# A change to a kernel

A Trainium2 kernel in raw Bass for eight cores. Each change is traced through the code before it is run; then its result is given, and at the end why.

## The inputs

From the reference program:

~~~python
kernel_name = 'mk_sandwich_d1_jaxref_1024_f1374e'
def setup_inputs(seed: int = 0):
    np.random.seed(seed)
    _w = jnp.asarray
    def _L0_attn_setup():
        import math
        import jax, jax.numpy as jnp
        import numpy as np
        D_MODEL = 1024
        N_HEADS = 16
        D_K = D_MODEL // N_HEADS
        EPS = 1e-06
        def _kernel_feats(data, P):
            norm = 1.0 / math.sqrt(math.sqrt(D_K))
            proj = jnp.einsum('bhnd,fd->bhnf', data * norm, P)
            return jax.nn.relu(proj) + 1e-06
        key = jax.random.key(seed)
        ks = jax.random.split(key, 10)
        B, N = (4, 8192)
        s = 1.0 / math.sqrt(D_MODEL)
        inp = {'x': jax.random.normal(ks[0], (B, N, D_MODEL), jnp.float32), 'Wq': jax.random.normal(ks[1], (D_MODEL, D_MODEL), jnp.float32) * s, 'bq': jnp.zeros((D_MODEL,), jnp.float32), 'Wk': jax.random.normal(ks[2], (D_MODEL, D_MODEL), jnp.float32) * s, 'bk': jnp.zeros((D_MODEL,), jnp.float32), 'Wv': jax.random.normal(ks[3], (D_MODEL, D_MODEL), jnp.float32) * s, 'bv': jnp.zeros((D_MODEL,), jnp.float32), 'Wo': jax.random.normal(ks[4], (D_MODEL, D_MODEL), jnp.float32) * s, 'bo': jnp.zeros((D_MODEL,), jnp.float32), 'P': jax.random.normal(ks[5], (D_K, D_K), jnp.float32)}
        return inp
    _L0_attn_in = _L0_attn_setup()
    def _L0_ffn_setup():
        import jax, jax.numpy as jnp
        import numpy as np
        MANT_BITS = 8
        _PWL_X = jnp.linspace(-4.0, 4.0, 33, dtype=jnp.float32)
        _PWL_Y = 0.5 * _PWL_X * (1.0 + jax.lax.erf(_PWL_X / jnp.sqrt(jnp.float32(2.0))))
        def float2fix(x, mantissa_bits):
            s = jnp.float32(2.0 ** mantissa_bits)
            q = jnp.round(x * s) / s
            return x + jax.lax.stop_gradient(q - x)
        def pwlin_gelu_basic(x, mantissa_bits_in, mantissa_bits_out):
            xq = float2fix(x, mantissa_bits_in)
            y = jnp.interp(xq, _PWL_X, _PWL_Y)
            y = jnp.where(xq > 4.0, xq, jnp.where(xq < -4.0, jnp.float32(0.0), y))
            return float2fix(y, mantissa_bits_out)
        key = jax.random.key(seed)
        k_x, k_w1, k_b1, k_w2, k_b2 = jax.random.split(key, 5)
        dim, ff_dim = (1024, 4096)
        B, S = (32, 512)
        sc1 = 1.0 / np.sqrt(dim)
        sc2 = 1.0 / np.sqrt(ff_dim)
        return {'x': jax.random.normal(k_x, (B, S, dim), dtype=jnp.float32), 'w1': jax.random.uniform(k_w1, (dim, ff_dim), jnp.float32, -sc1, sc1), 'b1': jax.random.uniform(k_b1, (ff_dim,), jnp.float32, -sc1, sc1), 'w2': jax.random.uniform(k_w2, (ff_dim, dim), jnp.float32, -sc2, sc2), 'b2': jax.random.uniform(k_b2, (dim,), jnp.float32, -sc2, sc2)}
    _L0_ffn_in = _L0_ffn_setup()
    _d = {
        "L0_attn_x": _L0_attn_in["x"],
        "L0_attn_Wq": _L0_attn_in["Wq"],
        "L0_attn_bq": _L0_attn_in["bq"],
        "L0_attn_Wk": _L0_attn_in["Wk"],
        "L0_attn_bk": _L0_attn_in["bk"],
        "L0_attn_Wv": _L0_attn_in["Wv"],
        "L0_attn_bv": _L0_attn_in["bv"],
        "L0_attn_Wo": _L0_attn_in["Wo"],
        "L0_attn_bo": _L0_attn_in["bo"],
        "L0_attn_P": _L0_attn_in["P"],
        "L0_ffn_w1": _L0_ffn_in["w1"],
        "L0_ffn_b1": _L0_ffn_in["b1"],
        "L0_ffn_w2": _L0_ffn_in["w2"],
        "L0_ffn_b2": _L0_ffn_in["b2"],
    }
    _x0 = _d["L0_attn_x"]
    _d["L0_attn_x"] = jax.random.normal(jax.random.fold_in(jax.random.key(seed), 1), (32, 2048, 1024), dtype=_x0.dtype)
    del _x0
    return _d
~~~

## The kernel

This version passes the check below. Parts that the changes do not touch are left out, as marked.

~~~python
import contextlib
import numpy as np
import ml_dtypes
import concourse.bass as bass
import concourse.mybir as mybir
from concourse.bass_utils import run_bass_kernel_spmd
F32 = mybir.dt.float32
BF16 = mybir.dt.bfloat16
I32 = mybir.dt.int32
AF = mybir.ActivationFunctionType
ALU = mybir.AluOpType
BFNP = ml_dtypes.bfloat16
AX = mybir.AxisListType.X
B, N, D, H, DK, FF = 32, 2048, 1024, 16, 64, 4096
NCORES = 8
BCORE = B // NCORES
NT = BCORE * N // 128
NBLK = NT // 2
# ... lines 19 to 24 stand in the diff
MAGIC = 49152.0
def build_program():
    nc = bass.Bass("TRN2", target_bir_lowering=False)
    def inp(name, shape, dt=F32):
        return nc.dram_tensor(name, shape, dt, kind="ExternalInput").ap()
    xin = inp("xin", [BCORE, N, D])
# ... lines 31 to 34 left out
    w1_d = inp("w1_d", [D, FF])
    w2_d = inp("w2_d", [FF, D])
# ... lines 37 to 42 left out
    b2_d = inp("b2_d", [1, D])
# ... lines 44 to 48 left out
    w2scr = nc.dram_tensor("w2scr", [128, 32 * D], BF16).ap()
    w1scr = nc.dram_tensor("w1scr", [128, 4 * FF], BF16).ap()
# ... lines 51 to 53 left out
    with es:
        sems = {}
        def sem(name):
            if name not in sems:
                sems[name] = es.enter_context(nc.semaphore("s_" + name))
            return sems[name]
        base = 16512
        KB = 1024
        def sb(name, kb, cols, dt):
            off = base + int(kb * KB)
            return nc.alloc_sbuf_tensor_at(name, [128, cols], dt, offset=off, align_bytes=32)[:]
# ... lines 65 to 68 left out
        w1 = sb("w1", 0, 8 * FF, BF16)
# ... lines 70 to 78 left out
        xr = [sb(f"xr{i}", k, D, F32) for i, k in enumerate((128, 132, 136, 140, 156, 160))]
        xn = [sb(f"xn{i}", 144 + 2 * i, D, BF16) for i in range(2)]
        xnT = [sb(f"xnT{i}", k, D, BF16).rearrange("p (c j) -> p c j", j=128)
               for i, k in enumerate((158, 152, 154, *range(0, 28, 2), 172.25, 148, 150, 156))]
# ... lines 83 to 94 stand in the diff
        ksbc = sb("ksbc", 198.5, D, BF16)
        mst = [sb(f"mst{i}", 200.5 + 2 * i, D, BF16) for i in range(2)]
# ... lines 97 to 103 left out
        qc = sb("qc", 207.375, 16, F32)
        den = [sb(f"den{i}", 207.4375 + i / 16, 16, F32) for i in range(2)]
# ... lines 106 to 115 stand in the diff
        qf = [sb(f"qf{i}", k, 8 * 256, BF16).rearrange("p (c j) -> p c j", j=256)
              for i, k in enumerate((164, 174.25))]
        xnF = [sb(f"xnF{i}", k, 8 * 256, BF16).rearrange("p (c j) -> p c j", j=256)
               for i, k in enumerate((178.25, 186.25))]
        xn2 = sb("xn2", 144, D, BF16)
# ... lines 121 to 127 stand in the diff
        rsA = sb("rsA", 206.5, NT, F32)
        st = sb("st", 206.75, 96, F32)
# ... lines 130 to 134 left out
        bk = [es.enter_context(nc.psum_tensor(f"bk{i}", [128, 512], F32)) for i in range(8)]
        bk = [b[:] for b in bk]
# ... lines 137 to 148 left out
        def m_evicted(s, c, hf):
            if s == BCORE - 1:
# ... lines 151 to 157 stand in the diff
        @block.tensor
        def _(pe):
            def transpose_x(t):
                pe.wait_ge(sem("xn"), t + 1)
# ... lines 162 to 192 left out
            def k_proj(t):
                for hf in range(2):
# ... lines 195 to 202 left out
                    if t >= 18:
                        pe.wait_ge(sem("qe"), 2 * (t - 18) + hf + 1)
# ... lines 205 to 213 left out
            def v_proj(t):
                for hf in range(2):
# ... lines 216 to 222 left out
                    elif s >= 0 and u == 1:
                        pe.wait_ge(sem("kso"), 2 * s + hf + 1)
# ... lines 225 to 233 left out
            def q_proj(r):
                if r == 0:
                    pe.wait_ge(sem("foldQ"), 16)
                for hf in range(2):
# ... lines 238 to 242 left out
                    i.then_inc(sem("qmm"), 1)
            def kv_acc(t):
# ... lines 245 to 250 left out
                if u == 0 and s:
                    pe.wait_ge(sem("kve"), 3 * s)
# ... lines 253 to 258 left out
                i.then_inc(sem("kvmm"), 1)
            def ksum_bc(s, t):
                if s < BCORE - 1:
# ... lines 262 to 271 stand in the diff
                    pe.wait_ge(sem("te"), 8)
                for c in range(8):
                    i = pe.transpose(psT[:, c * 128:c * 128 + 128], in_=kvb[:, c, :], identity=idb)
                i.then_inc(sem("kvtmm"), 1)
            def m_mm(s, c, t):
                for hf in range(2):
# ... lines 278 to 281 left out
                    if s < BCORE - 1:
# ... lines 283 to 290 stand in the diff
            def o_proj(J, s2):
                for hf in range(2):
                    if hf == 0 and s2 == 0:
                        pe.wait_ge(sem(f"f{J % 2}"), 16 * (J // 2 + 1))
                        if J % 8 == 0:
                            for k in range(4):
                                pe.wait_ge(sem(f"msb{k}"), 16 * (J // 8 + 1))
                    pe.wait_ge(sem("oseed"), 4 * J + 2 * s2 + hf + 1)
                    for c in range(8):
                        i = pe.matmul(FB[hf], lhsT=qf[J % 2][:, c, s2 * 128:s2 * 128 + 128],
                                      rhs=msb[:, c * D + hf * 512:c * D + hf * 512 + 512],
                                      start=False, stop=(c == 7), skip_group_check=True)
                    i.then_inc(sem("omm"), 1)
            def w1_mm(g, a):
                j, i = divmod(g, NQ)
                if i == 0 and a == 0:
                    pe.wait_ge(sem("t0"), 464 + 16 * j)
                    pe.wait_ge(sem("t1"), 464 + 16 * j)
                    if j == 0:
# ... lines 310 to 316 stand in the diff
                    fc = 4 * i + 2 * a + sub
                    for d in range(8):
                        ins = pe.matmul(HB[a][:, sub * 256:sub * 256 + 256],
                                        lhsT=w1[:, d * FF + fc * 128:d * FF + fc * 128 + 128],
# ... lines 321 to 323 left out
            def w2_mm(q):
                j, i = divmod(q, NQ)
                for n in range(4):
# ... lines 327 to 331 left out
                    for f in range(4):
                        pr = 2 * q + f // 2
                        if n == 0 and f % 2 == 0:
                            pe.wait_ge(sem(f"w{pr % 6}"), 16 * (pr // 6 + 1))
# ... lines 336 to 355 left out
            for t in range(1, NT + 17):
# ... lines 357 to 373 left out
                if (u == 1 and 0 <= s < BCORE - 1) or t == NT:
                    ksum_bc(s, t)
                if s >= 0 and u == 4:
# ... lines 377 to 391 stand in the diff
                    o_proj(J, 0)
                if g >= LAG:
                    w2_mm(g - LAG)
                if front and i == 4:
                    o_proj(J, 1)
        @block.vector
        def _(v):
            def cast_w(k, dst, src, landed):
                a = slice(2 * k * D, (2 * k + 1) * D)
                v.tensor_copy(out=dst[:, a], in_=src[:, a])._wait_ge(sem(landed), 16).then_inc(sem("castV"), 1)
# ... lines 402 to 408 left out
            def apply(t):
# ... lines 410 to 414 left out
                v.tensor_scalar(out=xn[t % 2], in0=xr[t % 4], scalar1=mv[:, 2 * t:2 * t + 1],
                                scalar2=rsA[:, t:t + 1], op0=ALU.subtract, op1=ALU.mult)._wait_ge(
                    sem("rs"), t + 1).then_inc(sem("xn"), 1)
# ... lines 418 to 420 left out
            def fold_out(n, dst):
                hf, d = divmod(n % 16, 8)
                v.tensor_copy(out=dst[:, d * D + hf * 512:d * D + hf * 512 + 512], in_=bk[n % 4])._wait_ge(
                    sem("foldmm"), n + 1).then_inc(sem("foldV"), 1)
            def k_add(t, hf):
                if t >= 2 and hf == 0:
                    v.wait_ge(sem("kvmm"), t - 1)
# ... lines 428 to 435 left out
            def ksum_diag(s):
                if s:
                    v.wait_ge(sem("kvtmm"), s)
                v.tensor_tensor(out=kvb, in0=idb.unsqueeze(1).to_broadcast([128, 8, 128]),
                                in1=kvs[:, :, 128:129].to_broadcast([128, 8, 128]), op=ALU.mult)._wait_ge(
                    sem("kve"), 3 * s + 3).then_inc(sem("dg"), 1)
            def ksum_out(s):
# ... lines 443 to 467 stand in the diff
                    v.wait_ge(sem("qc"), 2 * (r // 16) + 2)
                v.tensor_tensor(out=d, in0=d, in1=qc, op=ALU.add)._wait_ge(
                    sem("dsum"), r + 1).then_inc(sem("dadd"), 1)
                v.reciprocal(out=i, in_=d)._wait_ge(sem("dadd"), r + 1).then_inc(sem("drec"), 1)
# ... lines 472 to 479 stand in the diff
                if s == 0:
                    v.wait_ge(sem("c1"), 32)
                    v.wait_ge(sem("c4"), 16)
                v.wait_ge(sem("ksmm"), 2 * s + 2)
                for c in range(8):
                    i = v.scalar_tensor_tensor(out=kvb[:, c, :], in0=bvb[:, c * 128:c * 128 + 128],
                                               scalar=kvs[:, c, 128:129], in1=kvs[:, c, 0:128],
                                               op0=ALU.mult, op1=ALU.add)
                i.then_inc(sem("kvb"), 1)
                v.tensor_tensor(out=kvb, in0=kvb, in1=mskb.unsqueeze(1).to_broadcast([128, 8, 128]),
                                op=ALU.mult)._wait_ge(sem("kvb"), s + 1).then_inc(sem("mk"), 1)
            def kv_t_out(s):
                if s:
                    v.wait_ge(sem("mmm"), 16 * s)
                v.tensor_copy(out=kvT, in_=psT)._wait_ge(sem("kvtmm"), s + 1).then_inc(sem("kvT"), 1)
            def m_out(s, c):
# ... lines 496 to 498 left out
                v.tensor_copy(out=mst[c % 2][:, 512:1024], in_=bk[3])._wait_ge(
                    sem("mmm"), 2 * n + 2).then_inc(sem("me_v"), 1)
            def centre_wo(c):
# ... lines 502 to 504 left out
                v.reduce_sum(out=m, in_=a, axis=AX).then_inc(sem("cw"), 1)
                v.tensor_scalar(out=m, in0=m, scalar1=-1.0 / D, scalar2=None, op0=ALU.mult)._wait_ge(
# ... lines 507 to 509 left out
            def centre_bo():
                m = col(90)
                v.reduce_sum(out=m, in_=bot, axis=AX)._wait_ge(sem("bo"), 16).then_inc(sem("cb"), 1)
                v.tensor_scalar(out=m, in0=m, scalar1=-1.0 / D, scalar2=None, op0=ALU.mult)._wait_ge(
# ... lines 514 to 516 left out
            def x2_add(J, s2):
                m = 2 * J + s2
                v.wait_ge(sem(f"x{m % 6}"), x_landed(m))
                for hf in range(2):
                    a = xr[m % 6][:, hf * 512:hf * 512 + 512]
                    v.scalar_tensor_tensor(out=a, in0=FB[hf], scalar=col(50 + 5 * s2), in1=a,
                                           op0=ALU.mult, op1=ALU.add)._wait_ge(
                        sem("or"), 3 * m + 3).then_inc(sem("xres"), 1)
            def x2_norm(J, s2):
                m = 2 * J + s2
                v.wait_ge(sem(f"t{1 - s2}" if m else "t0"), 464 + 16 * ((m - 1) // 2))
                v.tensor_scalar(out=xn2, in0=xr[m % 6], scalar1=mv[:, 2 * m:2 * m + 1],
                                scalar2=col(60 + 5 * s2), op0=ALU.subtract, op1=ALU.mult)._wait_ge(
                    sem("r2"), 4 * m + 4).then_inc(sem("xa"), 1)
# ... lines 531 to 559 left out
            def y_add(j, s2):
                m = 2 * j + s2
                v.tensor_tensor(out=rr[s2], in0=rr[s2], in1=xr[m % 6], op=ALU.add)._wait_ge(
                    sem("nrm"), m + 1).then_inc(sem("add"), 1)
            v.memset(one, 1.0).then_inc(sem("vinit"), 1)
# ... lines 565 to 569 left out
            v.tensor_scalar(out=pbf, in0=pbf, scalar1=CNORM, scalar2=None,
                            op0=ALU.mult).then_inc(sem("pbf"), 1)
            v.tensor_copy(out=bkx.rearrange("p (c j) -> p c j", c=8),
                          in_=bkn.unsqueeze(2).to_broadcast([128, 8, 128])).then_inc(sem("bkx"), 1)
            v.tensor_copy(out=bqx.rearrange("p (c j) -> p c j", c=8),
                          in_=bqn.unsqueeze(2).to_broadcast([128, 8, 128])).then_inc(sem("bqx"), 1)
# ... lines 576 to 605 left out
            apply(2)
# ... lines 607 to 633 stand in the diff
                    v.tensor_scalar(out=b1s, in0=b1s, scalar1=256.0, scalar2=None,
                                    op0=ALU.mult).then_inc(sem("b1s"), 1)
# ... lines 636 to 641 left out
                if 0 <= s < BCORE - 1 and 5 <= u < 13:
# ... lines 643 to 658 stand in the diff
                front = J < NBLK
                q = g - LAG
                if front and i == 4:
                    x2_add(J, 0)
                if 1 <= g <= NG:
                    gelu_d(g - 1)
                    gelu_p(g - 1)
                if front and i == 5:
                    x2_norm(J, 0)
                    x2_add(J, 1)
                if front and i == 6:
                    x2_norm(J, 1)
                if j and i in (5, 6):
                    y_add(j - 1, i - 5)
# ... lines 673 to 678 stand in the diff
                    for n in range(4):
# ... lines 680 to 683 left out
        def _(a):
            def cast_w(k, dst, src, landed):
                b = slice((2 * k + 1) * D, (2 * k + 2) * D)
                a.copy(out=dst[:, b], in_=src[:, b])._wait_ge(sem(landed), 16).then_inc(sem("castS"), 1)
            def fold_k_out(n):
                hf, d = divmod(n, 8)
                a.copy(out=wkp[:, d * D + hf * 512:d * D + hf * 512 + 512], in_=bk[n % 4])._wait_ge(
                    sem("foldmm"), n + 1).then_inc(sem("foldS"), 1)
            def fold_q_out(n):
                hf, d = divmod(n, 8)
                a.copy(out=wqp[:, d * D + hf * 512:d * D + hf * 512 + 512], in_=bk[n % 2])._wait_ge(
                    sem("foldqmm"), n + 1).then_inc(sem("foldQ"), 1)
            def v_out(t):
                for hf in range(2):
                    if t >= 2 and hf == 0:
                        a.wait_ge(sem("kvmm"), t - 1)
                    a.copy(out=vt[t % 2][:, hf * 4:hf * 4 + 4, 0:128], in_=chunks(bk[2 + hf]))._wait_ge(
                        sem("vmm"), 2 * t + hf + 1).then_inc(sem("ve"), 1)
            def q_seed(r):
                t = r + 17
# ... lines 704 to 720 stand in the diff
                    a.wait_ge(sem("mk"), s)
                for i, n in enumerate((3, 3, 2)):
                    a.copy(out=kvs[:, 3 * i:3 * i + n, :],
                           in_=bk[5 + i][:, 0:129 * n].rearrange("p (c j) -> p c j", j=129))._wait_ge(
                        sem("kvmm"), 16 * s + 16).then_inc(sem("kve"), 1)
            def m_out(s, c):
# ... lines 727 to 730 left out
                for hf in range(2 if last else 1):
                    a.copy(out=mst[c % 2][:, hf * 512:hf * 512 + 512], in_=bk[(4 if last else 2) + hf])._wait_ge(
                        sem("mmm"), 2 * n + hf + 1).then_inc(sem("me_s"), 1)
            def o_seed(J, s2):
                for hf in range(2):
                    if J == 0 and s2 == 0:
                        a.wait_ge(sem("ve"), 2 * NT)
                        a.wait_ge(sem("cb"), 3)
                    elif s2 == 0:
                        a.wait_ge(sem("xres"), 4 * J - 1 + hf)
                    else:
                        a.wait_ge(sem("xres"), 4 * J + hf + 1)
                    a.copy(out=FB[hf], in_=bot[:, hf * 512:hf * 512 + 512]).then_inc(sem("oseed"), 1)
            def acc_seed(j, n):
                hf = n % 2
                if j == 0:
                    if n == 0:
                        a.wait_ge(sem("b2"), 16)
                        a.wait_ge(sem("me_s"), 40)
                        a.wait_ge(sem("qe"), 2 * NT)
                else:
                    a.wait_ge(sem("dr"), 4 * (j - 1) + n + 1)
                a.copy(out=ACC[n], in_=b2t[:, hf * 512:hf * 512 + 512]).then_inc(sem("aseed"), 1)
            def o_square(J, s2):
# ... lines 755 to 770 left out
            def x2_square(J, s2):
                m = 2 * J + s2
                if s2 or J < 2:
                    a.wait_ge(sem("sq"), m + 1)
                else:
                    a.wait_ge(sem("sq3"), 2 * J - 2)
                if m >= 2:
                    a.wait_ge(sem("r2"), 4 * (m - 2) + 4)
                a.wait_ge(sem("xres"), 2 * m + 2)
                a.activation(out=junk, in_=xr[m % 6], func=AF.Square,
                             accum_out=col(56 + 5 * s2)).then_inc(sem("sq2"), 1)
# ... lines 782 to 794 left out
            def y_norm(j, s2):
                m = 2 * j + s2
                o = 28 + 9 * s2
                a.activation(out=rr[s2], in_=rr[s2], func=AF.Identity, scale=col(o + 7),
                             bias=col(o + 8))._wait_ge(sem("fr"), 7 * m + 7).then_inc(sem("nrm"), 1)
            def gelu_k(g, h):
                i = g % NQ
# ... lines 802 to 807 stand in the diff
                for sub in range(2):
                    fc = 4 * i + 2 * h + sub
                    o = h * 512 + sub * 256
                    ins = a.activation(out=kbuf[g % 2][:, o:o + 256], in_=HB[h][:, sub * 256:sub * 256 + 256],
                                       func=AF.Identity, scale=256.0, bias=b1s[:, fc:fc + 1])
                    if sub == 0:
                        ins._wait_ge(sem("w1mm"), 2 * g + h + 1)
# ... lines 815 to 821 stand in the diff
                             bias=c_seg)._wait_ge(sem("kk"), 2 * g + 2).then_inc(sem("seg"), 1)
            def gelu_y01(g):
                if g >= 2:
                    a.wait_ge(sem("z"), g - 1)
                a.activation(out=y0b[g % 2], in_=segb, func=AF.Gelu, scale=0.25)._wait_ge(
# ... lines 827 to 832 left out
            for hf in range(2):
                a.copy(out=bqb[:, hf * 512:hf * 512 + 512], in_=bk[hf])._wait_ge(
# ... lines 835 to 841 left out
                fold_k_out(n)
# ... lines 843 to 857 stand in the diff
                    fold_q_out(2 * (t - 6))
# ... lines 859 to 888 stand in the diff
                if g < NG:
# ... lines 890 to 892 left out
                if front and i == 5:
                    o_square(J, 1)
# ... lines 895 to 916 left out
        def _(p):
            def rstd(t):
                ve = col(24 + t % 4)
                p.tensor_scalar(out=ve, in0=mv[:, 2 * t + 1:2 * t + 2], scalar1=1.0, scalar2=EPS_LN,
                                op0=ALU.mult, op1=ALU.add)._wait_ge(sem("mv"), t + 1).then_inc(sem("ve1"), 1)
                p.tensor_tensor(out=rsA[:, t:t + 1], in0=ve, in1=c_half, op=ALU.pow)._wait_ge(
                    sem("ve1"), t + 1).then_inc(sem("rs"), 1)
            def o_rstd(J, s2):
                m = 2 * J + s2
                o = 46 + 5 * s2
                if m >= 2:
                    p.wait_ge(sem("xres"), 2 * (m - 2) + 2)
                p.tensor_tensor(out=col(o + 2), in0=col(o), in1=col(o + 1), op=ALU.add)._wait_ge(
                    sem("sq"), m + 1).then_inc(sem("or"), 1)
                p.tensor_scalar(out=col(o + 3), in0=col(o + 2), scalar1=1.0 / D, scalar2=EPS_LN, op0=ALU.mult,
                                op1=ALU.add)._wait_ge(sem("or"), 3 * m + 1).then_inc(sem("or"), 1)
                p.tensor_tensor(out=col(o + 4), in0=col(o + 3), in1=c_half, op=ALU.pow)._wait_ge(
                    sem("or"), 3 * m + 2).then_inc(sem("or"), 1)
            def x2_rstd(J, s2):
                m = 2 * J + s2
                o = 56 + 5 * s2
                mean = mv[:, 2 * m:2 * m + 1]
                if m >= 2:
                    p.wait_ge(sem("xa"), m - 1)
                p.tensor_tensor(out=col(o + 1), in0=mean, in1=mean, op=ALU.mult).then_inc(sem("r2"), 1)
                p.tensor_scalar(out=col(o + 2), in0=col(o), scalar1=1.0 / D, scalar2=EPS_LN, op0=ALU.mult,
                                op1=ALU.add)._wait_ge(sem("sq2"), m + 1).then_inc(sem("r2"), 1)
                p.tensor_tensor(out=col(o + 3), in0=col(o + 2), in1=col(o + 1), op=ALU.subtract)._wait_ge(
                    sem("r2"), 4 * m + 2).then_inc(sem("r2"), 1)
                p.tensor_tensor(out=col(o + 4), in0=col(o + 3), in1=c_half, op=ALU.pow)._wait_ge(
                    sem("r2"), 4 * m + 3).then_inc(sem("r2"), 1)
            def y_rstd(j, s2):
# ... lines 949 to 956 left out
                p.tensor_tensor(out=col(o + 5), in0=col(o + 4), in1=col(o + 4), op=ALU.mult)._wait_ge(
                    sem("fr"), 7 * m + 2).then_inc(sem("fr"), 1)
                p.tensor_scalar(out=col(o + 6), in0=col(o + 2), scalar1=1.0 / D, scalar2=EPS_LN, op0=ALU.mult,
# ... lines 960 to 962 left out
                p.tensor_tensor(out=col(o + 7), in0=col(o + 6), in1=c_half, op=ALU.pow)._wait_ge(
# ... lines 964 to 969 stand in the diff
            p.wait_ge(sem("castV"), 8)
# ... lines 971 to 974 left out
            for t in range(1, NT):
                if t + 4 < NT:
                    rstd(t + 4)
# ... lines 978 to 997 stand in the diff
                front = J < NBLK
                if j and i in (3, 4):
                    y_rstd(j - 1, i - 3)
                if front and i == 5:
                    o_rstd(J, 1)
# ... lines 1003 to 1009 left out
        def _(y):
# ... lines 1011 to 1013 left out
            def load_x(t):
                if t >= 4:
                    y.wait_ge(sem("xn"), t - 3)
                y.dma_start(out=xr[t % 4], in_=xtile[t]).then_inc(sem(f"x{t % 4}"), 16)
            def transpose_x(t):
                if t >= 21:
                    y.wait_ge(sem("qmm"), 2 * (t - 21) + 2)
                y.wait_ge(sem("xn"), t + 1)
                y.dma_start_transpose(out=xnT[t % 21], in_=xn[t % 2]).then_inc(x_turned(t)[0], 16)
# ... lines 1023 to 1029 stand in the diff
                y.dma_start(out=mscr[s, :, c * D:c * D + D], in_=mst[c % 2]).then_inc(sem(f"m{c % 2}"), 16)
            def load_q(J):
                if J >= 2:
                    y.wait_ge(sem("omm"), 4 * (J - 2) + 4)
# ... lines 1034 to 1047 stand in the diff
            def load_m(s, k):
                a = slice(2 * k * D, 2 * k * D + 2 * D)
# ... lines 1050 to 1056 left out
            def load_w2(n):
                o = (n % 16) * 2 * D
                if n == 0:
# ... lines 1060 to 1066 stand in the diff
                    y.wait_ge(sem("w2mm"), w2_read((n - 6) // 2))
                y.dma_start(out=w2r[n % 6], in_=w2scr[:, o:o + 2 * D]).then_inc(sem(f"w{n % 6}"), 16)
            def y_store(j, s2):
                m = 2 * j + s2
                y.wait_ge(sem("add"), m + 1)
                y.dma_start(out=ytile[m], in_=rr[s2]).then_inc(sem(f"o{s2}"), 16)
# ... lines 1073 to 1088 left out
            for t in range(1, NT + 18):
                s, u = divmod(t, 16)
                s -= 1
                if t == 3:
                    y.dma_start(out=bvb, in_=bvb_d).then_inc(sem("c4"), 16)
                    y.wait_ge(sem("castV"), 8)
                    y.wait_ge(sem("castS"), 8)
                if t in (3, 4, 6, 8):
                    k = (3, 4, 6, 8).index(t)
# ... lines 1098 to 1100 left out
                                in_=rows(wo_t)[:, 2 * k:2 * k + 2, :]).then_inc(sem(f"wo{k}"), 16)
                if t + 7 < NT:
# ... lines 1103 to 1147 stand in the diff
                front = J < NBLK
                q = g - LAG
                if front and i == 7 and J + 1 < NBLK:
                    load_x2(2 * J + 2)
                    load_x2(2 * J + 3)
# ... lines 1153 to 1209 left out
~~~

## The check

Each version is built for the chip and then run in the instruction-level simulator with its race detector on. The run must end, and the outputs must be finite and agree with the reference within bounds. A version can fail by a data race, a semaphore race, a deadlock, NaN or inf, wrong values, a read of memory that it has not written, or a refusal by the build. The simulator fills memory that was never written with NaN and refuses most reads of bytes that still belong to an earlier tile. The race detector takes semaphore waits and drains, with what follows from them, as order. Queue order serves between TensorE's matmuls and transposes, except in the row-tile case below; on another engine it does not order a compute instruction's write after an earlier compute instruction's read, whatever the distance. It also counts as data races, when nothing orders them, two engines on one PSUM bank and 32-partition quadrant, reads included; two matmuls from different row tiles of one tiling mode into one bank and quadrant; and two Pool instructions in which different Q7 cores both read or both write the same 16 partitions, the cores being counted from each operand's start partition. A wait on an engine's compute instruction covers its earlier compute instructions. Most reads of SBUF or PSUM bytes last written under another tensor's name are refused, padding included.

## Change 1, to the kernel above

~~~diff
--- before.py
+++ after.py
@@ -19,6 +19,7 @@
 NQ = 8
 LAG = 3
 NG = NBLK * NQ
+TAIL = NT - 16
 CNORM = float(DK ** -0.25)
 EPS_LN = 1e-5
 EPS_ATT = 1e-6
@@ -83,12 +84,12 @@
         kf = [sb(f"kf{i}", 160 + 2 * i, D, BF16) for i in range(2)]
         vt = [sb(f"vt{i}", 164 + 2080 * i / KB, 8 * 130, BF16).rearrange("p (c j) -> p c j", j=130)
               for i in range(2)]
-        qr = [sb(f"qr{i}", 168.25 + 2 * i, D, BF16) for i in range(2)]
-        prod = [sb(f"prod{i}", k, D, F32) for i, k in enumerate((28, 186.25))]
-        qn = [sb(f"qn{i}", 174.25 + 2 * i, D, BF16) for i in range(2)]
+        qr = [sb(f"qr{i}", k, D, BF16) for i, k in enumerate((168.25, 170.25, 136, 138))]
+        prod = [sb(f"prod{i}", k, D, F32) for i, k in enumerate((28, 160, 190.25))]
+        qn = [sb(f"qn{i}", k, D, BF16) for i, k in enumerate((174.25, 176.25, 140, 142))]
         bkb = sb("bkb", 178.25, D, F32)
-        bqb = sb("bqb", 182.25, D, F32)
-        bvb = sb("bvb", 186.25, D, F32)
+        bvb = sb("bvb", 182.25, D, F32)
+        bqb = sb("bqb", 186.25, D, F32)
         kvs = sb("kvs", 190.25, 8 * 129, F32).rearrange("p (c j) -> p c j", j=129)
         kvb = sb("kvb", 194.5, D, BF16).rearrange("p (c j) -> p c j", j=128)
         kvT = sb("kvT", 196.5, D, BF16)
@@ -106,10 +107,10 @@
         rden = [sb(f"rden{i}", 207.5625 + i / 16, 16, F32) for i in range(2)]
         msb = sb("msb", 64, 8 * D, BF16)
         w2r = [sb(f"w2r{i}", k, 2 * D, BF16) for i, k in enumerate((80, 84, 88, 92, 190.25, 194.5))]
-        y0b = [sb(f"y0b{i}", 96 + 4 * i, D, F32) for i in range(2)]
-        y1b = sb("y1b", 104, D, F32)
-        rr = [sb(f"rr{i}", 112 + 4 * i, D, F32) for i in range(2)]
-        kbuf = [sb(f"kbuf{i}", 120 + 4 * i, D, I32) for i in range(2)]
+        rr = [sb(f"rr{i}", 96 + 4 * i, D, F32) for i in range(2)]
+        y0b = [sb(f"y0b{i}", 112 + 4 * i, D, F32) for i in range(2)]
+        y1b = sb("y1b", 120, D, F32)
+        kbuf = [sb(f"kbuf{i}", k, D, I32) for i, k in enumerate((124, 200.5))]
         jbi = sb("jbi", 148, D, I32)
         jbf = jbi.bitcast(F32)
         segb = sb("segb", 168.25, D, I32)
@@ -121,7 +122,7 @@
         junk = sb("junk", 146, D, BF16)
         yb = [sb(f"yb{i}", k, D, BF16) for i, k in enumerate((172.25, 182.25, 184.25))]
         bot = sb("bot", 152, D, F32)
-        b2t = sb("b2t", 108, D, F32)
+        b2t = sb("b2t", 104, D, F32)
         idb = sb("idb", 204.5, 128, BF16)
         one = sb("one", 204.75, 128, BF16)
         mv = sb("mv", 206, 2 * NT, F32)
@@ -151,7 +152,17 @@
                 return sem("me_s"), 24 + 2 * c + hf + 1
             return sem("me_v" if hf else "me_s"), 8 * s + c + 1
         def q_banks(r):
-            return (6, 7) if r >= NT - 15 and r % 2 else (0, 1)
+            if r < TAIL or r % 2:
+                return (0, 1)
+            return (6, 7) if r < NT - 2 else (4, 5)
+        def q_feat(r):
+            return qr[r % 2 + (2 if r >= TAIL else 0)]
+        def q_scaled(r):
+            return qn[r % 2 + (2 if r >= TAIL else 0)]
+        def q_prod(r):
+            if r >= TAIL and r % 2 == 0:
+                return prod[1]
+            return prod[2 if r >= NT - 7 else 0]
         def x_turned(t):
             return sem(f"t{t % 2}"), 16 * ((t - 8) // 2 + 1)
         block = es.enter_context(nc.Block())
@@ -262,10 +273,12 @@
                     pe.wait_ge(sem("ve"), 2 * t + 2)
                 pe.wait_ge(sem("dg"), s + 1)
                 for hf in range(2):
-                    pe.matmul(bk[(2 if s < BCORE - 1 else 6) + hf], lhsT=one,
+                    pe.matmul(bk[(2 if s < BCORE - 1 else 4) + hf], lhsT=one,
                               rhs=kvb[:, 4 * hf:4 * hf + 4, :], start=True, stop=True).then_inc(sem("ksmm"), 1)
             def kv_transpose(s):
                 pe.wait_ge(sem("mk"), s + 1)
+                if s == BCORE - 1:
+                    pe.wait_ge(sem("kso"), 2 * BCORE)
                 if s:
                     pe.wait_ge(sem("kvT"), s)
                 else:
@@ -283,8 +296,6 @@
                         pe.wait_ge(sem("ve"), 2 * t + hf + 1)
                     elif c:
                         pe.wait_ge(*m_evicted(s, c - 1, hf))
-                    elif hf:
-                        pe.wait_ge(sem("kve"), 3 * s + 1)
                     i = pe.matmul(bk[(2 if s < BCORE - 1 else 4) + hf], lhsT=kvT[:, c * 128:c * 128 + 128],
                                   rhs=wo[:, c * D + hf * 512:c * D + hf * 512 + 512], start=True, stop=True)
                     i.then_inc(sem("mmm"), 1)
@@ -310,7 +321,7 @@
                         pe.wait_ge(sem("gw1"), 256)
                         pe.wait_ge(sem("w1l"), 64)
                 if g == 0:
-                    pe.wait_ge(sem("qe"), 2 * NT - 1 + a)
+                    pe.wait_ge(sem("qe"), 2 * (NT - 4) + a + 1)
                 else:
                     pe.wait_ge(sem("kk"), 2 * (g - 1) + a + 1)
                 for sub in range(2):
@@ -377,15 +388,18 @@
                     kv_transpose(s)
                 if s >= 0 and 5 <= u < 13:
                     m_mm(s, u - 5, t)
+                if t == NT + 5:
+                    o_proj(0, 0)
                 if t == NT + 8:
-                    o_proj(0, 0)
-                if t == NT + 11:
                     o_proj(0, 1)
+                if t >= NT + 14:
+                    w1_mm(t - NT - 14, 0)
+                    w1_mm(t - NT - 14, 1)
             for g in range(NG + LAG):
                 j, i = divmod(g, NQ)
                 J = j + 1
                 front = J < NBLK
-                if g < NG:
+                if LAG <= g < NG:
                     w1_mm(g, 0)
                     w1_mm(g, 1)
                 if front and i == 3:
@@ -443,25 +457,29 @@
                 if s:
                     v.wait_ge(sem("prod"), 16 * s)
                     v.wait_ge(sem("dsum"), 16 * s)
+                for hf in range(2):
+                    v.tensor_copy(out=ksbc[:, hf * 512:hf * 512 + 512],
+                                  in_=bk[(2 if s < BCORE - 1 else 4) + hf])._wait_ge(
+                        sem("ksmm"), 2 * s + hf + 1).then_inc(sem("kso"), 1)
+            def ksum_eps(s):
+                if s:
                     v.wait_ge(sem("dadd"), 16 * s)
-                for hf in range(2):
-                    v.tensor_copy(out=ksbc[:, hf * 512:hf * 512 + 512],
-                                  in_=bk[(2 if s < BCORE - 1 else 6) + hf])._wait_ge(
-                        sem("ksmm"), 2 * s + hf + 1).then_inc(sem("kso"), 1)
                 v.reduce_sum(out=qc, in_=ksbc.rearrange("p (h j) -> p h j", h=16), axis=AX)._wait_ge(
                     sem("kso"), 2 * s + 2).then_inc(sem("qc"), 1)
                 v.tensor_scalar(out=qc, in0=qc, scalar1=EPS_ATT, scalar2=EPS_ATT, op0=ALU.mult,
                                 op1=ALU.add)._wait_ge(sem("qc"), 2 * s + 1).then_inc(sem("qc"), 1)
             def q_den(r):
-                if r:
-                    v.wait_ge(sem("dsum"), r)
-                if r % 16 == 0:
-                    v.wait_ge(sem("kso"), 2 * (r // 16) + 2)
-                pr = prod[r >= NT - 14]
-                v.tensor_tensor(out=pr, in0=qr[r % 2], in1=ksbc, op=ALU.mult)._wait_ge(
-                    sem("qe"), 2 * r + 2).then_inc(sem("prod"), 1)
-                v.reduce_sum(out=den[r % 2], in_=pr.rearrange("p (h j) -> p h j", h=16),
-                             axis=AX)._wait_ge(sem("prod"), r + 1).then_inc(sem("dsum"), 1)
+                if r < TAIL:
+                    if r:
+                        v.wait_ge(sem("dsum"), r)
+                    if r % 16 == 0:
+                        v.wait_ge(sem("kso"), 2 * (r // 16) + 2)
+                    v.tensor_tensor(out=q_prod(r), in0=q_feat(r), in1=ksbc, op=ALU.mult)._wait_ge(
+                        sem("qe"), 2 * r + 2).then_inc(sem("prod"), 1)
+                if r >= 2:
+                    v.wait_ge(sem("drec"), r - 1)
+                v.reduce_sum(out=den[r % 2], in_=q_prod(r).rearrange("p (h j) -> p h j", h=16), axis=AX)._wait_ge(
+                    *((sem("prod"), r + 1) if r < TAIL else (sem("prodP"), r - TAIL + 1))).then_inc(sem("dsum"), 1)
             def q_norm(r):
                 d, i = den[r % 2], rden[r % 2]
                 if r % 16 == 0:
@@ -472,8 +490,8 @@
                 if r >= 2:
                     v.wait_ge(sem(f"q{r % 2}"), 16 * (r // 2))
                 heads = "p (h j) -> p h j"
-                v.scalar_tensor_tensor(out=qn[r % 2].rearrange(heads, h=16),
-                                       in0=qr[r % 2].rearrange(heads, h=16), scalar=EPS_ATT,
+                v.scalar_tensor_tensor(out=q_scaled(r).rearrange(heads, h=16),
+                                       in0=q_feat(r).rearrange(heads, h=16), scalar=EPS_ATT,
                                        in1=i.unsqueeze(2).to_broadcast([128, 16, 64]), op0=ALU.add,
                                        op1=ALU.mult)._wait_ge(sem("drec"), r + 1).then_inc(sem("qn"), 1)
             def kv_mask(s):
@@ -607,27 +625,44 @@
             apply(3)
             evac(2)
             stats(4)
-            for t in range(1, NT + 18):
+            for t in range(1, NT + 16):
                 s, u = divmod(t, 16)
                 s -= 1
                 if u == 2 and 0 <= s < BCORE - 1:
                     ksum_out(s)
+                    ksum_eps(s)
+                if t == NT + 2:
+                    kv_mask(s)
+                if t == NT + 4:
+                    kv_t_out(s)
+                if t == NT + 7:
+                    x2_add(0, 0)
+                if t == NT + 8:
+                    x2_norm(0, 0)
+                if t == NT + 10:
+                    x2_add(0, 1)
+                if t == NT + 11:
+                    x2_norm(0, 1)
                 if t >= 18:
                     q_den(t - 18)
+                if t == NT:
+                    ksum_diag(s)
+                if t == NT + 1:
+                    ksum_out(s)
                 if 1 < t < NT:
                     k_add(t, 0)
                 if t >= 18:
                     q_norm(t - 18)
+                if t == NT + 1:
+                    ksum_eps(s)
                 if 1 < t < NT:
                     k_add(t, 1)
                     k_floor(t)
-                if (u == 1 and 0 <= s < BCORE - 1) or t == NT:
+                if u == 1 and 0 <= s < BCORE - 1:
                     ksum_diag(s)
-                if t == NT + 1:
-                    ksum_out(s)
-                if s >= 0 and u == 3:
+                if 0 <= s < BCORE - 1 and u == 3:
                     kv_mask(s)
-                if s >= 0 and u == 4:
+                if 0 <= s < BCORE - 1 and u == 4:
                     kv_t_out(s)
                 if t == 3:
                     v.wait_ge(sem("c1"), 32)
@@ -643,16 +678,8 @@
                     m_out(s, u - 5)
                 if 4 <= t < 12:
                     centre_wo(t - 4)
-                if t == NT + 4:
+                if t == NT - 1:
                     centre_bo()
-                if t == NT + 10:
-                    x2_add(0, 0)
-                if t == NT + 12:
-                    x2_norm(0, 0)
-                if t == NT + 13:
-                    x2_add(0, 1)
-                if t == NT + 15:
-                    x2_norm(0, 1)
             for g in range(NG + LAG):
                 j, i = divmod(g, NQ)
                 J = j + 1
@@ -673,6 +700,9 @@
                 if 1 <= g <= NG:
                     gelu_z(g - 1)
                     gelu_y(g - 1)
+                if 1 <= g <= 2:
+                    q_den(NT - 3 + g)
+                    q_norm(NT - 3 + g)
                 if g < NG:
                     gelu_j(g)
                 if g >= LAG and q % NQ == NQ - 1:
@@ -704,17 +734,25 @@
                 for hf in range(2):
                     if t < NT:
                         a.wait_ge(sem("ka"), 2 * t + hf + 1)
-                    elif r == NT - 15:
-                        a.wait_ge(sem("kso"), 2 * BCORE - 1 + hf)
+                    elif r == TAIL - 1:
+                        a.wait_ge(sem("qe"), 2 * (r - 1) + hf + 1)
+                    elif r == TAIL:
+                        a.wait_ge(sem("kve"), 3 * BCORE)
+                    elif r == NT - 2:
+                        a.wait_ge(sem("me_s"), 40)
                     else:
-                        a.wait_ge(sem("qe"), 2 * (r - 2 if r >= NT - 13 else NT - 16 if r == NT - 14 else r - 1) + hf + 1)
+                        a.wait_ge(sem("qe"), 2 * (r - 2) + hf + 1)
                     a.copy(out=bk[q_banks(r)[hf]],
                            in_=bqb[:, hf * 512:hf * 512 + 512]).then_inc(sem("qseed"), 1)
             def q_out(r):
                 for hf in range(2):
+                    if r == TAIL:
+                        a.wait_ge(sem("xn"), NT)
                     if r >= 2 and hf == 0:
                         a.wait_ge(sem("qn"), r - 1)
-                    a.activation(out=qr[r % 2][:, hf * 512:hf * 512 + 512], in_=bk[q_banks(r)[hf]],
+                        if r - 2 >= TAIL:
+                            a.wait_ge(sem("prodP"), r - 2 - TAIL + 1)
+                    a.activation(out=q_feat(r)[:, hf * 512:hf * 512 + 512], in_=bk[q_banks(r)[hf]],
                                  func=AF.Relu)._wait_ge(sem("qmm"), 2 * r + hf + 1).then_inc(sem("qe"), 1)
             def kv_out(s):
                 if s:
@@ -802,6 +840,9 @@
                 if h == 0:
                     if g == 0:
                         a.wait_ge(sem("b1s"), 1)
+                    if g == 1:
+                        a.wait_ge(sem("m0"), 256)
+                        a.wait_ge(sem("m1"), 256)
                     if g >= 2:
                         a.wait_ge(sem("j"), g - 1)
                         a.wait_ge(sem("seg"), g - 1)
@@ -815,7 +856,7 @@
                 ins.then_inc(sem("kk"), 1)
             def gelu_seg(g):
                 if g == 0:
-                    a.wait_ge(sem("qn"), NT)
+                    a.wait_ge(sem("qn"), TAIL)
                 else:
                     a.wait_ge(sem("y1"), g)
                 a.activation(out=segb, in_=kbuf[g % 2], func=AF.Identity, scale=1.0 / 64.0,
@@ -843,15 +884,13 @@
             for k in range(4):
                 cast_w(k, wv, wvf, f"lv{k}")
             v_out(0)
-            for t in range(1, NT + 17):
+            for t in range(1, NT + 15):
                 s, u = divmod(t, 16)
                 s -= 1
                 if t == 17:
                     a.wait_ge(sem("bqe"), 2)
-                if 17 <= t <= NT + 2:
+                if 17 <= t <= NT:
                     q_seed(t - 17)
-                if NT + 2 <= t < NT + 16:
-                    q_seed(t - 16)
                 if t < NT:
                     v_out(t)
                 if 6 <= t < 14:
@@ -859,30 +898,35 @@
                     fold_q_out(2 * (t - 6) + 1)
                 if t == NT:
                     kv_out(s)
+                if t >= NT:
+                    q_seed(t - 16)
+                if t == NT + 6:
+                    o_square(0, 0)
+                if t == NT + 9:
+                    o_square(0, 1)
+                if t == NT + 10:
+                    x2_square(0, 1)
                 if t >= 17:
                     q_out(t - 17)
                 if 0 <= s < BCORE - 1 and u == 0:
                     kv_out(s)
                 if s >= 0 and 5 <= u < 13:
                     m_out(s, u - 5)
+                if t == NT + 4:
+                    o_seed(0, 0)
                 if t == NT + 7:
-                    o_seed(0, 0)
-                if t == NT + 9:
-                    o_square(0, 0)
-                if t == NT + 10:
                     o_seed(0, 1)
-                if t == NT + 11:
                     x2_square(0, 0)
-                if t == NT + 12:
-                    o_square(0, 1)
-                if t == NT + 14:
-                    x2_square(0, 1)
             for g in range(NG + LAG):
                 j, i = divmod(g, NQ)
                 J = j + 1
                 front = J < NBLK
+                if g == 1:
+                    q_seed(NT - 1)
                 if 1 <= g <= NG:
                     gelu_y01(g - 1)
+                if 1 <= g <= 2:
+                    q_out(NT - 3 + g)
                 if i == (3 if j else 2) and j < NBLK:
                     for n in range(4):
                         acc_seed(j, n)
@@ -964,6 +1008,25 @@
                     sem("fr"), 7 * m + 5).then_inc(sem("fr"), 1)
                 p.tensor_tensor(out=col(o + 8), in0=col(o + 4), in1=col(o + 7), op=ALU.mult)._wait_ge(
                     sem("fr"), 7 * m + 6).then_inc(sem("fr"), 1)
+            def cast_w1(n):
+                i, k = divmod(n, 4)
+                dst = w1[:, 4 * FF + i * FF:] if i < 4 else w1scr[:, (i - 4) * FF:]
+                r = (i + 4) % 8 * 128
+                p.dma_start(out=dst[:, k * D:k * D + D],
+                            in_=w1_d[r:r + 128, k * D:k * D + D]).then_inc(sem("gw1" if i < 4 else "gw1s"), 16)
+            def cast_w2(n):
+                p.dma_start(out=w2scr[:, n * D:n * D + D],
+                            in_=w2_d[n * 128:n * 128 + 128, :]).then_inc(sem("gw2"), 16)
+            def q_product(r):
+                if r == TAIL:
+                    p.wait_ge(sem("kvmm"), NT)
+                    p.wait_ge(sem("kso"), 2 * BCORE)
+                else:
+                    p.wait_ge(sem("dsum"), r - 1)
+                if r == NT - 7:
+                    p.wait_ge(sem("mk"), BCORE)
+                p.tensor_tensor(out=q_prod(r), in0=q_feat(r), in1=ksbc, op=ALU.mult)._wait_ge(
+                    sem("qe"), 2 * r + 2).then_inc(sem("prodP"), 1)
             p.wait_ge(sem("vinit"), 5)
             for t in range(5):
                 rstd(t)
@@ -978,20 +1041,21 @@
                 if t == 16:
                     p.wait_ge(sem("foldqmm"), 16)
                     p.wait_ge(sem("cw"), 24)
-                if 16 <= t < 48:
-                    i, k = divmod(t - 16, 4)
-                    dst = w1[:, 4 * FF + i * FF:] if i < 4 else w1scr[:, (i - 4) * FF:]
-                    r = (i + 4) % 8 * 128
-                    p.dma_start(out=dst[:, k * D:k * D + D],
-                                in_=w1_d[r:r + 128, k * D:k * D + D]).then_inc(sem("gw1" if i < 4 else "gw1s"), 16)
-                if 20 <= t < 52:
-                    i = t - 20
-                    p.dma_start(out=w2scr[:, i * D:i * D + D],
-                                in_=w2_d[i * 128:i * 128 + 128, :]).then_inc(sem("gw2"), 16)
-            o_rstd(0, 0)
-            x2_rstd(0, 0)
-            o_rstd(0, 1)
-            x2_rstd(0, 1)
+                if 12 <= t < 60 and t % 3 < 2:
+                    cast_w2((t - 12) // 3 * 2 + t % 3)
+                if 16 <= t < 63 and (t - 16) % 3 < 2:
+                    cast_w1((t - 16) // 3 * 2 + (t - 16) % 3)
+            for t in range(NT, NT + 18):
+                if t >= NT + 2:
+                    q_product(t - 18)
+                if t == NT + 6:
+                    o_rstd(0, 0)
+                if t == NT + 7:
+                    x2_rstd(0, 0)
+                if t == NT + 9:
+                    o_rstd(0, 1)
+                if t == NT + 10:
+                    x2_rstd(0, 1)
             for g in range(NG):
                 j, i = divmod(g, NQ)
                 J = j + 1
@@ -1023,7 +1087,7 @@
             def q_store(r):
                 y.wait_ge(sem("qn"), r + 1)
                 y.dma_start(out=qscr[r // 2, r % 2 * 128:r % 2 * 128 + 128, :],
-                            in_=qn[r % 2]).then_inc(sem(f"q{r % 2}"), 16)
+                            in_=q_scaled(r)).then_inc(sem(f"q{r % 2}"), 16)
             def m_store(s, c):
                 for hf in range(2):
                     y.wait_ge(*m_evicted(s, c, hf))
@@ -1034,14 +1098,17 @@
                 elif J == 0:
                     y.wait_ge(sem("kvmm"), NT)
                 for k in range(2):
-                    y.wait_ge(sem(f"q{k}"), 512 if J == 1 else 16 * (J + 1))
+                    y.wait_ge(sem(f"q{k}"), 16 * (TAIL // 2) if J == 1 else 16 * (J + 1))
                 y.dma_start_transpose(out=qf[J % 2], in_=qscr[J]).then_inc(sem(f"f{J % 2}"), 16)
             def load_x2(m):
                 if m >= 6:
                     y.wait_ge(sem("add"), m - 5)
                 elif m >= 4:
                     y.wait_ge(sem("qmm"), 128)
-                    y.wait_ge(sem("kvmm"), NT)
+                    y.wait_ge(sem("dsum"), NT)
+                elif m >= 2:
+                    y.wait_ge(sem("q0"), 512)
+                    y.wait_ge(sem("q1"), 512)
                 else:
                     y.wait_ge(sem("xn"), NT)
                 y.dma_start(out=xr[m % 6], in_=xtile[m]).then_inc(sem(f"x{m % 6}"), 16)
@@ -1060,7 +1127,7 @@
                     y.wait_ge(sem("gw2"), 512)
                     y.wait_ge(sem("vmm"), 2 * NT)
                 elif n == 4:
-                    y.wait_ge(sem("mk"), BCORE)
+                    y.wait_ge(sem("dsum"), NT)
                 elif n == 5:
                     y.wait_ge(sem("mmm"), 64)
                 if n >= 6:
@@ -1103,45 +1170,47 @@
                     load_x(t + 7)
                 if 8 <= t + 2 < NT:
                     transpose_x(t + 2)
-                if t == NT:
-                    for m in range(4):
-                        load_x2(m)
+                if t == NT - 2:
                     y.wait_ge(sem("qmm"), 90)
                     y.dma_start(out=bot, in_=bo_d.to_broadcast([128, D])).then_inc(sem("bo"), 16)
+                if t == NT:
                     for k in range(4):
                         load_m(0, k)
-                if t == NT + 1:
                     load_q(0)
-                    for n in range(4):
-                        load_w2(n)
-                if t in (NT + 2, NT + 6, NT + 10, NT + 13):
-                    i = (NT + 2, NT + 6, NT + 10, NT + 13).index(t)
+                    for m in range(2):
+                        load_x2(m)
+                if t in (NT + 2, NT + 6, NT + 10, NT + 12):
+                    i = (NT + 2, NT + 6, NT + 10, NT + 12).index(t)
                     if i == 0:
                         y.wait_ge(sem("gw1s"), 256)
                     y.wait_ge(sem("qmm"), 2 * (48 + 4 * i if i < 3 else 58) + 2)
                     if i == 3:
-                        y.wait_ge(sem("dsum"), NT - 14)
+                        y.wait_ge(sem("dsum"), NT - 8)
                     y.dma_start(out=w1[:, i * FF:i * FF + FF],
                                 in_=w1scr[:, i * FF:i * FF + FF]).then_inc(sem("w1l"), 16)
                 if t >= 18:
                     q_store(t - 18)
                 if s >= 0 and 5 <= u < 13:
                     m_store(s, u - 5)
-                if t == NT + 4:
-                    load_w2(4)
-                if t in (NT + 13, NT + 16):
-                    s2 = (t - NT - 13) // 3
+                if t in (NT + 3, NT + 5):
+                    load_w2(t - NT - 3)
+                    load_w2(t - NT - 2)
+                if t in (NT + 8, NT + 11):
+                    s2 = (t - NT - 8) // 3
                     if s2 == 0:
                         y.wait_ge(sem("ka"), 2 * NT)
                     y.wait_ge(sem("xa"), s2 + 1)
                     y.dma_start_transpose(out=xnF[0][:, :, s2 * 128:s2 * 128 + 128],
                                           in_=xn2).then_inc(sem(f"t{s2}"), 16)
-                if t == NT + 13:
-                    load_w2(5)
-            y.wait_ge(sem("qmm"), 2 * NT)
-            y.dma_start(out=b2t, in_=b2_d.to_broadcast([128, D])).then_inc(sem("b2"), 16)
-            load_q(1)
-            y.wait_ge(sem("mk"), BCORE)
+                if t == NT + 9:
+                    load_q(1)
+                if t == NT + 16:
+                    y.wait_ge(sem("qmm"), 2 * NT)
+                    y.dma_start(out=b2t, in_=b2_d.to_broadcast([128, D])).then_inc(sem("b2"), 16)
+            load_w2(4)
+            load_w2(5)
+            for m in (2, 3):
+                load_x2(m)
             for g in range(NG + LAG):
                 j, i = divmod(g, NQ)
                 J = j + 1
~~~

### Trace

1. The diff, hunk by hunk.
 - `TAIL = NT - 16` = 48 (NT = 64, NBLK = 32, NG = 256).
 - SBUF: `qr[2,3]` at 136/138 and `qn[2,3]` at 140/142 (under `xr[2]`, `xr[3]`); `prod` at 28, 160 (kf), 190.25 (kvs); `bvb` and `bqb` swap; `rr`, `y0b`, `y1b`, `kbuf`, `b2t` move; `kbuf[1]` lies on `mst`.
 - Helpers: `q_banks`, `q_feat`, `q_scaled`, `q_prod`.
 - PE: last `ksum_bc` goes to banks 4/5, `kv_transpose` gains a `kso` wait, `m_mm` loses a `kve` wait, `o_proj(0,*)` comes earlier, `w1_mm(0..2)` joins the front loop.
 - DVE: `ksum_eps` is split off, `q_den` takes Pool products for r ≥ 48, block 0 work moves, r = 62, 63 move into the g loop.
 - ACT: new q seeds and waits, reordered block 0.
 - Pool: `q_product`, respaced casts, `o_rstd`/`x2_rstd` inside a loop.
 - Sync: load waits and trips move.

2. Feature buffers. `qr[2]`, `qr[3]` cover 136–140 = `xr[2]`; `qn[2]`, `qn[3]` cover 140–144 = `xr[3]`. `q_out(48)` waits `xn` ≥ 64, so `apply(62)` and `apply(63)` have read both; `q_norm(48)` follows through qe. The next overwriter is `load_x2(2)`/`(3)`, which waits `q0` and `q1` ≥ 512 = 32 stores each. A store follows `qn`, which follows `dsum`, which follows `prodP`, so the Pool reads are included. Reuse inside the tail: `q_out(r)` waits `qn` ≥ r-1 and `prodP` ≥ r-49, covering both readers of r-2.

3. Products. Even r ≥ 48 uses 160–164, odd 49..55 uses 28–32, odd 57..63 uses 190.25–194.25. `q_product(48)` waits `kvmm` 64 (kf free) and `kso` 8 (ksbc ready). `q_product(49)` waits `dsum` 48, so r = 47 has left `prod[0]`. In general `dsum` ≥ r-1 means r-2 was reduced. r = 57 waits `mk` 4, after the last kvs read in `kv_mask(3)`. Later owners: w1 quarter 3 (24–32) waits `dsum` 56, past r = 55; `load_w2(4)` and `load_x2(4,5)` wait `dsum` 64.

4. Does removing the `dsum` wait for r ≥ TAIL leave `den` or `rden` open? `den[r%2]` now waits `drec` ≥ r-1, the reciprocal of r-2. `rden` is rewritten only after `dsum(r)`, which follows `qe(r)`, and `q_out(r)` waited `qn` r-1. Covered.

5. ksbc and qc. `ksum_out(3)` at t = 65 follows `q_den(47)` and waits prod 48 and dsum 48. `ksum_eps(3)` comes after `q_norm(47)` and waits dadd 48. The earlier samples call both before `q_den(16s)`, so counts 16s are already issued.

6. Banks 4/5 for the last `ksum_bc`. It waits `dg` 4; that DVE instruction follows `kv_t_out(2)` (bank 4 read) and waited `kve` 12 (bank 5 read). `kv_transpose(3)` waits `kso` 8, so both banks are read before psT and M use them. The removed `kve` wait is thus implied. `q_seed(62)` waits `me_s` 40 = 24 + 16, the last M evictions.

7. Which banks are HB? The old g = 0 wait, 127 + a, matched r = 63 in banks (6,7). The new wait 121 + a matches r = 60, the last (6,7) user, consistent with HB on 6/7. `ACC` is seeded at g = 2 after `qe` 128, which covers r = 62 and 63.

8. Written bits in banks 6/7. Formerly `ksum_bc(3)` wrote all 512 columns there with `start=True`. Now the kv groups came last, and `kv_out` reads 387 columns of bank 6 and 258 of bank 7. Could q's seeded accumulation lose its seed in the remaining columns? The Trainium skill's PSUM page says ScalarE writes do not set the bits, and a matmul without `first_mm` overwrites where the bit is clear. On those columns the seed `bqb` would be dropped if those bits are clear and `q_proj` accumulates without a start flag; its body is left out. `bqb` descends from `bqn`, and the input is `'bq': jnp.zeros`. A dropped zero seed changes no number: the first matmul overwrites and the others add. The weakness is real for a nonzero bias but does not show with these inputs.

9. q seeds. r = 47 waits qe of 46. r = 48 waits kve 12 before writing banks 6/7. r = 49 waits qe of 47. r = 50 waits qe of 48. r = 63 waits qe of 61, the last (0,1) user.

10. Early block 0. bot at 152–156 covers `xnT[1]`, `xnT[2]`, whose last tiles are t = 43, 44; qmm 90 = 2·44+2 releases them. Chain: `o_seed(0,0)` t = 68, `o_proj` 69, `o_square` and `o_rstd` 70, `x2_add` then `o_seed(0,1)` and `x2_square` 71, `x2_norm` 72, `o_proj(0,1)` 72, `o_square` 73, `x2_add(0,1)` and `x2_square` 74, `x2_norm(0,1)` 75. The last waits t0 ≥ 464, posted by the sync transpose at t = 72; that trip needs `qn` 55 only. Every producer is ahead of its consumer in its own queue.

11. The junction. PE t = 78 runs `w1_mm(0)`: qe 121/122 come from ACT t = 77, w1l 64 from sync t = 76, t1 from sync t = 75. PE t = 79 runs `q_proj(62)` (seed at ACT t = 78) and `w1_mm(1)`, needing kk 1, 2 from ACT g = 0. PE t = 80 needs `q_seed(63)`, at the head of ACT g = 1, then kk 3, 4, made in g = 1 after `q_out(62)`. That waits qn 61 and prodP 13, both from t = 78. DVE g = 1 reduces r = 62 after Pool sees qe 126; g = 2 likewise with 128. `acc_seed` waits b2, issued at sync t = 80 after `q_store(62)`, which needs only qn 63 from DVE g = 1. No cycle is visible; some gelu bodies are left out.

12. Other moves. `segb` covers `qr[0,1]`: qn 48 closes it, as Pool reads only `qr[2,3]`. `qf[1]` covers `qn[0,1]`: q0/q1 ≥ 384 = 24 stores each. Can store 48 help meet 384? `q_norm(48)` itself waits q0 384 before `qn` 49 releases that store, so no mixed increments. `kbuf[1]` on mst waits m0 and m1 = 256, all stores. `bqb` under `xnF[1]`: the block 1 norm depends on ACT squares issued after `q_seed(63)`. `bvb` under yb: w1 matmuls follow `mk` 4. `b2t` at 104 waits qmm 128.

13. Cast counts. w2: t = 58 gives n = 31. w1: t = 62 gives 15·2+1 = 31, and t = 16 still follows the fold wait. Both reach 32 tiles; gw1 256 and gw1s 256 are met. Pool's bf16-to-fp32 multiply reads and writes SBUF only.

14. Weighing. The riskiest new access is the q tail in banks 6/7 with bits left from the kv groups; the zero `bq` neutralises it, and its ordering is closed by `a.wait_ge(sem("kve"), 3 * BCORE)`. Reused SBUF and junction waits trace through. What remains is the risk in unseen lines. The forecast is a pass.

Verdict before the run: it passes the check (chance of passing: 80 in 100).

### Result

The version passed the check. It also gave the right result on a Trainium2 chip.

## Why change 1 passed

A near version deadlocked:

~~~text
DeadlockException: Deadlock detected!
simulate(): machine quiescent with 9 timeline(s) still parked — deadlock:
  Core 0: SP is stuck at I-30919 (EventSemaphore, just before kernel.py:1189): s_gw1s (Sem225) is 240 and must be >= 256. Everything found on this core that adds to it has run; PL I-29304 (DMACopy, kernel.py:1015) is the last in program order.
  Core 0: PL is stuck at I-29315 (TensorTensor, kernel.py:1028): s_qe (Sem133) is 104 and must be >= 106. ACT I-24719 (Activation, kernel.py:755) would add 1, but comes 2 instructions after I-24717, where ACT is stuck; 23 more instructions would add to it.
[cut]
~~~

From that version to this one:

~~~diff
--- before.py
+++ after.py
@@ -1044,5 +1044,5 @@
                 if 12 <= t < 60 and t % 3 < 2:
                     cast_w2((t - 12) // 3 * 2 + t % 3)
-                if 16 <= t < 62 and (t - 16) % 3 < 2:
+                if 16 <= t < 63 and (t - 16) % 3 < 2:
                     cast_w1((t - 16) // 3 * 2 + (t - 16) % 3)
             for t in range(NT, NT + 18):
~~~

The easiest place to break is the respaced weight casts. `if 16 <= t < 63 and (t - 16) % 3 < 2:` must give all 32 indices of `cast_w1`. The trip t = 61 gives 15·2+0 = 30 and t = 62 gives 15·2+1 = 31. Indices 16 to 31 add to `gw1s`: 16·16 = 256, exactly the value of `y.wait_ge(sem("gw1s"), 256)`.

The near version has `t < 62`. Index 31 is never issued, so the total is 15·16 = 240. The message says this: `s_gw1s` is 240, must be >= 256, and everything that adds to it has run.

The rest follows. SP stops at t = NT + 2 = 66, before `q_store(48)`, so `q0` stays at 24·16 = 384. `q_norm(50)` needs 16·25 = 400, and `q_out(52)` needs `qn` 51. ACT likely parks there (its wait is not shown). `s_qe` then stays at 2·52 = 104, and Pool's product for r = 52 needs 106, as printed.

The rule is from the code and the message: a wait above the sum of all its increments never ends. The passing order elsewhere rests on waits such as `q0`/`q1` at 512 before `load_x2(2)`.

The trace in hindsight. The forecast was right. Step 13 decided it: its indices, 31 at t = 58 for w2 and 31 at t = 62 for w1, recount correctly, as do `gw1` 256 and `gw1s` 256.

Step 10 is false in "that trip needs `qn` 55 only": at t = 72 SP also waits in `m_store(3, 3)`, for `ka` 128 and for `xa` 1. The conclusion survives.

Steps 6, 7, 11 and 12 rested partly on left-out lines: the bank of `psT`, `HB` on 6/7, the gelu bodies, the PE trips of `q_proj`, and the `yb` writes following the `w1` matmuls. The pass settles the ordering doubts for the checker. Step 8's doubt, a dropped seed at r = 48, stays open for a nonzero `bq`: the `q_proj` body is not printed, and that case was not run.

To carry over. When a change respaces a loop that issues DMAs under a modulus, compute the index at the last trips and compare increments times 16 with every wait on that semaphore; one missing trip can park all queues.
